# Start-up path of batch 0: halved first load of x, layer-norm statistics and normalisation shared between the Scalar and Vector engines, rope transposes moved to another PSUM buffer, and waits on weight loads regrouped

A Trainium2 kernel in raw Bass, reviewed for correctness before it was run.

## The reference

~~~python
import numpy as np
import jax
import jax.numpy as jnp
def _softmax(x, axis=-1):
    return jax.nn.softmax(x, axis=axis)
def _gelu(x):
    return jax.nn.gelu(x, approximate=True)
def _silu(x):
    return jax.nn.silu(x)
def _sigmoid(x):
    return jax.nn.sigmoid(x)
def _layernorm(x, axis=-1, eps=1e-05):
    m = jnp.mean(x, axis=axis, keepdims=True)
    v = jnp.var(x, axis=axis, keepdims=True)
    return (x - m) / jnp.sqrt(v + eps)
def _scatter_add(tgt, idx, src, axis=0):
    return tgt.at[idx].add(src)
def _segment_sum(src, seg, n):
    return jax.ops.segment_sum(src, seg, n)
kernel_name = 'mk_adaln_d1_jaxref_r4_bd0e4c'
def setup_inputs(seed: int=0):
    np.random.seed(seed)
    _w = jnp.asarray
    def _L0_attn_setup():
        import jax, jax.numpy as jnp
        import numpy as np
        B, S, D = (4, 1024, 256)
        H = 8
        DK = D // H
        DV = D // H
        KLEPE = 5
        ROPE_BASE = 10000.0
        def rotate_half(x):
            x1, x2 = jnp.split(x, 2, axis=-1)
            return jnp.concatenate([-x2, x1], axis=-1)
        def rope_sin_cos(seq_len, dim):
            inv_freq = 1.0 / ROPE_BASE ** (jnp.arange(0, dim, 2, dtype=jnp.float32) / dim)
            freqs = jnp.arange(seq_len, dtype=jnp.float32)[:, None] * inv_freq[None, :]
            emb = jnp.concatenate([freqs, freqs], axis=-1)
            return (jnp.sin(emb), jnp.cos(emb))
        def mala_attn(q, k, v):
            sin, cos = rope_sin_cos(q.shape[1], q.shape[-1])
            sin, cos = (sin[None, :, None, :], cos[None, :, None, :])
            q = q * cos + rotate_half(q) * sin
            k = k * cos + rotate_half(k) * sin
            scale = q.shape[-1] ** (-0.5)
            seq_len = q.shape[1]
            kv = jnp.einsum('bshd,bshe->bhde', k, v)
            ksum = k.sum(axis=1)
            vsum = v.sum(axis=1)
            num = jnp.einsum('bshd,bhde->bshe', q, kv) * scale + vsum[:, None, :, :]
            den = jnp.einsum('bshd,bhd->bsh', q, ksum) * scale + seq_len
            return num / den[..., None]
        def lepe_conv(v, w, b):
            Bb, Ss = (v.shape[0], v.shape[1])
            x = v.transpose(0, 2, 3, 1).reshape(Bb, H * DV, Ss)
            y = jax.lax.conv_general_dilated(x, w, window_strides=(1,), padding=[(KLEPE // 2, KLEPE // 2)], dimension_numbers=('NCH', 'OIH', 'NCH'), feature_group_count=H * DV)
            y = y + b[None, :, None]
            return y.reshape(Bb, H, DV, Ss).transpose(0, 3, 1, 2)
        key = jax.random.key(seed)
        ks = jax.random.split(key, 8)
        w = 0.02
        return {'hidden_states': jax.random.normal(ks[0], (B, S, D), dtype=jnp.float32), 'Wq': jax.random.normal(ks[1], (D, D), dtype=jnp.float32) * w, 'Wk': jax.random.normal(ks[2], (D, D), dtype=jnp.float32) * w, 'Wv': jax.random.normal(ks[3], (D, D), dtype=jnp.float32) * w, 'Wg': jax.random.normal(ks[4], (D, D), dtype=jnp.float32) * w, 'Wo': jax.random.normal(ks[5], (D, D), dtype=jnp.float32) * w, 'lepe_w': jax.random.normal(ks[6], (D, 1, KLEPE), dtype=jnp.float32) * 0.1, 'lepe_b': jnp.zeros((D,), dtype=jnp.float32)}
    _L0_attn_in = _L0_attn_setup()
    def _L0_ffn_setup():
        import jax, jax.numpy as jnp
        import numpy as np
        H = 256
        E = 32
        I = 128
        TOP_K = 6
        IS = 256
        NORM_MIN = 1e-12
        B, S = (2, 256)
        key = jax.random.key(seed)
        ks = jax.random.split(key, 8)
        sc = 0.02
        return {'hidden_states': jax.random.normal(ks[0], (B, S, H), jnp.float32), 'router_weight': jax.random.normal(ks[1], (E, H), jnp.float32) * sc, 'e_score_bias': jnp.zeros((E,), jnp.float32), 'gate_up_proj': jax.random.normal(ks[2], (E, 2 * I, H), jnp.float32) * sc, 'down_proj': jax.random.normal(ks[3], (E, H, I), jnp.float32) * sc, 'shared_gate_w': jax.random.normal(ks[4], (IS, H), jnp.float32) * sc, 'shared_up_w': jax.random.normal(ks[5], (IS, H), jnp.float32) * sc, 'shared_down_w': jax.random.normal(ks[6], (H, IS), jnp.float32) * sc}
    _L0_ffn_in = _L0_ffn_setup()
    _L0_c = _w((lambda *s: np.random.randn(*s).astype(np.float32) * 0.05)(4, 256))
    _L0_wmod = _w((lambda *s: np.random.randn(*s).astype(np.float32) * 0.05)(256, 6 * 256) * 256 ** (-0.5))
    _d = {'L0_attn_hidden_states': _L0_attn_in['hidden_states'], 'L0_attn_Wq': _L0_attn_in['Wq'], 'L0_attn_Wk': _L0_attn_in['Wk'], 'L0_attn_Wv': _L0_attn_in['Wv'], 'L0_attn_Wg': _L0_attn_in['Wg'], 'L0_attn_Wo': _L0_attn_in['Wo'], 'L0_attn_lepe_w': _L0_attn_in['lepe_w'], 'L0_attn_lepe_b': _L0_attn_in['lepe_b'], 'L0_ffn_router_weight': _L0_ffn_in['router_weight'], 'L0_ffn_e_score_bias': _L0_ffn_in['e_score_bias'], 'L0_ffn_gate_up_proj': _L0_ffn_in['gate_up_proj'], 'L0_ffn_down_proj': _L0_ffn_in['down_proj'], 'L0_ffn_shared_gate_w': _L0_ffn_in['shared_gate_w'], 'L0_ffn_shared_up_w': _L0_ffn_in['shared_up_w'], 'L0_ffn_shared_down_w': _L0_ffn_in['shared_down_w'], 'L0_c': _L0_c, 'L0_wmod': _L0_wmod}
    _x0 = _d['L0_attn_hidden_states']
    _d['L0_attn_hidden_states'] = jax.random.normal(jax.random.fold_in(jax.random.key(seed), 1), (4, 1024, 256), dtype=_x0.dtype)
    del _x0
    return _d
def reference(L0_attn_hidden_states, L0_attn_Wq, L0_attn_Wk, L0_attn_Wv, L0_attn_Wg, L0_attn_Wo, L0_attn_lepe_w, L0_attn_lepe_b, L0_ffn_router_weight, L0_ffn_e_score_bias, L0_ffn_gate_up_proj, L0_ffn_down_proj, L0_ffn_shared_gate_w, L0_ffn_shared_up_w, L0_ffn_shared_down_w, L0_c, L0_wmod):
    def _L0_attn_ref(hidden_states, Wq, Wk, Wv, Wg, Wo, lepe_w, lepe_b):
        import jax, jax.numpy as jnp
        import numpy as np
        B, S, D = (4, 1024, 256)
        H = 8
        DK = D // H
        DV = D // H
        KLEPE = 5
        ROPE_BASE = 10000.0
        def rotate_half(x):
            x1, x2 = jnp.split(x, 2, axis=-1)
            return jnp.concatenate([-x2, x1], axis=-1)
        def rope_sin_cos(seq_len, dim):
            inv_freq = 1.0 / ROPE_BASE ** (jnp.arange(0, dim, 2, dtype=jnp.float32) / dim)
            freqs = jnp.arange(seq_len, dtype=jnp.float32)[:, None] * inv_freq[None, :]
            emb = jnp.concatenate([freqs, freqs], axis=-1)
            return (jnp.sin(emb), jnp.cos(emb))
        def mala_attn(q, k, v):
            sin, cos = rope_sin_cos(q.shape[1], q.shape[-1])
            sin, cos = (sin[None, :, None, :], cos[None, :, None, :])
            q = q * cos + rotate_half(q) * sin
            k = k * cos + rotate_half(k) * sin
            scale = q.shape[-1] ** (-0.5)
            seq_len = q.shape[1]
            kv = jnp.einsum('bshd,bshe->bhde', k, v)
            ksum = k.sum(axis=1)
            vsum = v.sum(axis=1)
            num = jnp.einsum('bshd,bhde->bshe', q, kv) * scale + vsum[:, None, :, :]
            den = jnp.einsum('bshd,bhd->bsh', q, ksum) * scale + seq_len
            return num / den[..., None]
        def lepe_conv(v, w, b):
            Bb, Ss = (v.shape[0], v.shape[1])
            x = v.transpose(0, 2, 3, 1).reshape(Bb, H * DV, Ss)
            y = jax.lax.conv_general_dilated(x, w, window_strides=(1,), padding=[(KLEPE // 2, KLEPE // 2)], dimension_numbers=('NCH', 'OIH', 'NCH'), feature_group_count=H * DV)
            y = y + b[None, :, None]
            return y.reshape(Bb, H, DV, Ss).transpose(0, 3, 1, 2)
        Bb, Ss, _ = hidden_states.shape
        q = (hidden_states @ Wq.T).reshape(Bb, Ss, H, DK)
        k = (hidden_states @ Wk.T).reshape(Bb, Ss, H, DK)
        v = (hidden_states @ Wv.T).reshape(Bb, Ss, H, DV)
        o_gate = hidden_states @ Wg.T
        o = mala_attn(q, k, v) + lepe_conv(v, lepe_w, lepe_b)
        o = o.reshape(Bb, Ss, H * DV) * o_gate
        return o @ Wo.T
    def _L0_ffn_ref(hidden_states, router_weight, e_score_bias, gate_up_proj, down_proj, shared_gate_w, shared_up_w, shared_down_w):
        import jax, jax.numpy as jnp
        import numpy as np
        H = 256
        E = 32
        I = 128
        TOP_K = 6
        IS = 256
        NORM_MIN = 1e-12
        B, S = (2, 256)
        b, s, h = hidden_states.shape
        x = hidden_states.reshape(-1, h)
        T = x.shape[0]
        shared_out = jax.nn.silu(x @ shared_gate_w.T) * (x @ shared_up_w.T) @ shared_down_w.T
        xf = x.astype(jnp.float32)
        router_logits = xf @ router_weight.T
        routing_weights = jax.nn.softmax(router_logits, axis=-1)
        corrected = routing_weights + e_score_bias
        _, top_idx = jax.lax.top_k(corrected, TOP_K)
        top_w = jnp.take_along_axis(routing_weights, top_idx, axis=-1)
        top_w = top_w / jnp.clip(top_w.sum(axis=-1, keepdims=True), NORM_MIN)
        top_w = top_w.astype(x.dtype)
        combine = jnp.zeros((T, E), x.dtype).at[jnp.arange(T)[:, None], top_idx].add(top_w)
        gu = jnp.einsum('th,eih->tei', x, gate_up_proj)
        gate, up = jnp.split(gu, 2, axis=-1)
        hmid = jax.nn.silu(gate) * up
        y = jnp.einsum('tei,ehi->teh', hmid, down_proj)
        out = jnp.einsum('teh,te->th', y, combine) + shared_out
        return out.reshape(b, s, h)
    x = L0_attn_hidden_states
    mod = (_silu(L0_c) @ L0_wmod).reshape(L0_c.shape[0], 6, 1, -1)
    sa, ca, ga, sb, cb, gb = (mod[:, 0], mod[:, 1], mod[:, 2], mod[:, 3], mod[:, 4], mod[:, 5])
    ga = (2 * (ga >= 0) - 1) * jnp.maximum(jnp.abs(ga), 0.25)
    gb = (2 * (gb >= 0) - 1) * jnp.maximum(jnp.abs(gb), 0.25)
    h = _layernorm(x, axis=-1) * (1 + ca) + sa
    x = x + ga * _L0_attn_ref(h, L0_attn_Wq, L0_attn_Wk, L0_attn_Wv, L0_attn_Wg, L0_attn_Wo, L0_attn_lepe_w, L0_attn_lepe_b)
    h = _layernorm(x, axis=-1) * (1 + cb) + sb
    x = x + gb * _L0_ffn_ref(h, L0_ffn_router_weight, L0_ffn_e_score_bias, L0_ffn_gate_up_proj, L0_ffn_down_proj, L0_ffn_shared_gate_w, L0_ffn_shared_up_w, L0_ffn_shared_down_w)
    return x
_drawn_inputs = setup_inputs
def setup_inputs(seed=0):
    import zlib
    import numpy as np
    out = dict(_drawn_inputs(seed))
    spreads = {'L0_attn_lepe_b': (0.0, 0.8), 'L0_ffn_e_score_bias': (0.0, 0.8)}
    factors = {'L0_attn_Wq': 8.0,
     'L0_attn_Wk': 8.0,
     'L0_attn_Wv': 8.0,
     'L0_attn_Wg': 8.0,
     'L0_attn_Wo': 8.0,
     'L0_attn_lepe_w': 8.0,
     'L0_ffn_router_weight': 8.0,
     'L0_ffn_gate_up_proj': 8.0,
     'L0_ffn_down_proj': 8.0,
     'L0_ffn_shared_gate_w': 8.0,
     'L0_ffn_shared_up_w': 8.0,
     'L0_ffn_shared_down_w': 8.0,
     'L0_c': 8.0,
     'L0_wmod': 8.0}
    for name, (base, spread) in spreads.items():
        noise = np.random.default_rng([zlib.crc32(name.encode()), seed]).standard_normal(out[name].shape)
        drawn = base * np.exp(spread * noise) if base else spread * noise
        out[name] = jnp.asarray(drawn.astype(out[name].dtype))
    for name, factor in factors.items():
        out[name] = (out[name] * factor).astype(out[name].dtype)
    return out
~~~

## The kernel before

This version passed the check below.

Parts that the change does not touch are left out, as marked.

~~~python
from contextlib import ExitStack
import numpy as np
import concourse.bass as bass
from concourse import mybir
F32 = mybir.dt.float32
I32 = mybir.dt.int32
U32 = mybir.dt.uint32
ALU = mybir.AluOpType
ACT = mybir.ActivationFunctionType
AX_X = mybir.AxisListType.X
PE, DVE, ACTE = mybir.EngineType.PE, mybir.EngineType.DVE, mybir.EngineType.Activation
P = 128
B, S, D = 4, 1024, 256
H, DK = 8, 32
HW = DK // 2
C = D // P
HC = H // C
VW = P + 2
TILES = S // P
HALF = 512
HALVES = S // HALF
TPH = HALF // P
PAIRS = TILES // 2
T = B * S
NT = T // P
TAPS = 5
PAD = TAPS // 2
E, I, TOPK = 32, 128, 6
WCOLS = C * 2 * I + D
DOWN = C * 2 * I
MOD = 6 * D
EPS = 1e-5
GATE_MIN = 0.25
NORM_MIN = 1e-12
SENTINEL, MARK = -3e38, -2e38
RSQRT_SEED = float(0x5F3759DF)
ROW = D + 2 * E
REGION = T + P
BLOCKS = T * TOPK // P + E
OUT_ROWS = TOPK * T
BUF = 8
ROUNDS = BLOCKS // BUF
FIN = 4
AHEAD = 16
BY_DVE, BY_PE = [0, 1, 2, 3], [4, 5]
EVERY = 3
LAPS = 2
UNROLL = LAPS * BUF
PART = TPH
PARTS = NT // PART
ORDER = [0, 1, PARTS - 2, PARTS - 1] + list(range(2, PARTS - 2))
BEFORE = 4
LAST = list(range(BEFORE, PARTS))
TAIL = [i for pair in zip(LAST, range(BEFORE)) for i in pair]
FULL = (T - S) * TOPK // P - E
assert FULL == BLOCKS // 2 and FULL % UNROLL == 0
def adaln_block_kernel(nc, x, w_q, w_k, w_v, w_g, w_o, lepe_w, lepe_b, w_router, e_bias, w_experts,
                       w_sg, w_su, w_sd, c_t, w_mod, rope_dim, consts, rank_consts, out):
    ctx = ExitStack()
    with ctx:
        def sb(name, shape, dt=F32):
            return ctx.enter_context(nc.sbuf_tensor(name, shape, dt))
        def psum(name, shape):
            return ctx.enter_context(nc.psum_tensor(name, shape, F32))
        def sem(name):
            return ctx.enter_context(nc.semaphore(name))
        rows = nc.dram_tensor("expert_rows", ((E + 1) * REGION, ROW), F32, kind="Internal").ap()
        h2_cols = nc.dram_tensor("h2_cols", (PARTS - 2, P, C, HALF), F32, kind="Internal").ap()
        outs = nc.dram_tensor("expert_outs", (OUT_ROWS, D), F32, kind="Internal").ap()
# ... lines 70 to 95 left out
        ARENA = 40448
# ... lines 97 to 124 left out
        EARLY = at[0] // WCOLS
# ... lines 126 to 167 left out
        FIRST_AT, SECOND_AT = [0, 0, 1, 3], 2
# ... lines 169 to 193 left out
        ring_at = at[0]
        xb = take(BUF, ROW)
        hrow_even = take(TILES, ROW, overlay=ring_at)
        assert BUF == TILES
        at[0] = max(at[0], ring_at + 2 * C * HALF)
        hrows = [hrow_even, hrow_odd]
        LATE_AT = h1_at - C * HALF
        LATE = E - LATE_AT // WCOLS
        late = [take(C, HALF, overlay=LATE_AT + i * C * HALF) for i in range(3)]
        after_rows = [take(C, HALF, overlay=hrow_at + i * C * HALF) for i in range(2)]
        tail_in = [take(C, HALF) for _ in range(2)]
        shared_in = ([late[2], late[1]] + [h2t[:, :, hf * HALF:(hf + 1) * HALF] for hf in range(HALVES)]
                     + after_rows + tail_in)
        mid = ([late[0], late[2]] + [take(C, HALF, overlay=h2_at + i * C * HALF) for i in range(2)] * 2
               + [take(C, HALF, overlay=ring_at + i * C * HALF) for i in range(2)])
        rope_rows = take(2, TILES, HW)
        slots_i = [sb(f"slot_i{n}", [P, TILES, TOPK], U32) for n in range(2)]
        spare_v, spare_a = sb("spare_v", [P, 1]), sb("spare_a", [P, 4])
        s_spare = sem("s_spare_zeroed")
        dest = sb("dest", [P, BUF], U32)
        s_w_mod, s_w_proj, s_w = sem("s_modulation_in"), sem("s_projections_in"), sem("s_weights_in")
        s_x_first, s_x_rest = sem("s_x_first_in"), sem("s_x_rest_in")
        s_stored = sem("s_padding_block_and_h2_stored")
        s_scat = [sem(f"s_rows_scattered{b}") for b in range(B)]
        s_pad = sem("s_padding_written")
        s_wall = sem("s_experts_in")
        s_shared_in = sem("s_shared_weights_in")
        s_h2p = [sem(f"s_h2_part_in{i}") for i in range(PARTS)]
        s_out = sem("s_out_written")
        s_cond, s_mod_sums, s_cond_spread = sem("s_condition_silu"), sem("s_modulation_summed"), sem("s_condition_spread")
        s_mod_row, s_bcol = sem("s_mod_rows"), sem("s_mod_columns")
        s_rs = sem("s_inverse_roots")
        s_pad_row = sem("s_pad_row")
        s_link = sem("s_dve_link")
        s_means = [sem("s_means1"), sem("s_means2")]
        s_squares = [sem("s_squares1"), sem("s_squares2")]
        s_xhat = sem("s_xhat")
        s_tr = sem("s_transposed")
        s_h1 = sem("s_h1_copied")
        s_kvt, s_kvc = sem("s_v_turned"), sem("s_v_copied")
        s_ropet, s_rope = sem("s_rope_turned"), sem("s_rope_copied")
        s_qkp, s_vp, s_gp = sem("s_qk_projected"), sem("s_vt_projected"), sem("s_g_projected")
        s_qk, s_qkread, s_vt, s_g = sem("s_qk_rotated"), sem("s_qk_read"), sem("s_vt_copied"), sem("s_g_copied")
# ... lines 237 to 265 left out
        s_y, s_yc = sem("s_down"), sem("s_down_weighted")
        s_dest = sem("s_dest")
        s_put = [sem(f"s_outputs_put{i}") for i in range(BUF)]
        s_fin = [sem(f"s_outputs_in{i}") for i in range(PARTS)]
        s_fin_pe = [sem(f"s_outputs_in_for_tensor{i}") for i in range(PARTS)]
        s_acc, s_read, s_res = sem("s_planes_summed"), sem("s_planes_read"), sem("s_result")
        summed = [ps_narrow, ps_kv]
        block = ctx.enter_context(nc.Block())
        x_v = x.rearrange("b (t p) d -> b p t d", p=P)
        out_v = out.rearrange("b (t p) d -> p (b t) d", p=P)
        GATES = 2 * D
        MOD_LOADS = [(ct, c_t), (wmod[:, :, 0:GATES], w_mod[:, :, 0:GATES])]
        PROJ_LOADS = [(cst[:], consts), (wq, w_q), (wk, w_k), (rdim, rope_dim), (wv, w_v), (wg, w_g),
                      (wmod[:, :, GATES:], w_mod[:, :, GATES:])]
        LOADS = [(rcst[:], rank_consts), (wo, w_o), (lw, lepe_w), (lb, lepe_b), (wr, w_router), (ebias, e_bias)]
        SHARED_LOADS = [(wsg, w_sg), (wsu, w_su), (wsd, w_sd)]
        WAIT_MOD, WAIT_PROJ, WAIT_W = 16 * len(MOD_LOADS), 16 * len(PROJ_LOADS), 16 * len(LOADS)
        def rounds(engine, body):
            body(0, True, False, True)
            for b in range(1, B - 1):
                body(b, True, True, True)
            body(B - 1, True, True, False)
            body(B, False, True, False)
        def expert_of(engine, j):
            return nc.values_load(table[0:1, 0, bass.ds(j, 1)], engines=(engine,), min_val=0, max_val=E - 1,
                                  skip_runtime_bounds_check_because="the table's experts are kept under E when it is made")
        @block.sync
        def _(sp):
            sp.dma_start(x2[:, 0:TILES, :], x_v[0]).then_inc(s_x_first, 16)
            for dst, src in MOD_LOADS:
                sp.dma_start(dst, src).then_inc(s_w_mod, 16)
            for dst, src in PROJ_LOADS:
                sp.dma_start(dst, src).then_inc(s_w_proj, 16)
            for dst, src in LOADS:
                sp.dma_start(dst, src).then_inc(s_w, 16)
            for b in range(1, B):
                sp.dma_start(x2[:, b * TILES:(b + 1) * TILES, :], x_v[b]).then_inc(s_x_rest, 16)
            sp.wait_ge(s_pad_row, 1)
            sp.dma_start(rows[E * REGION:E * REGION + P, :], pad_row[:]).then_inc(s_stored, 16)
            def keep_h2(b):
                sp.wait_ge(s_h2t, (b + 1) * PAIRS)
                for hf in range(HALVES):
                    sp.dma_start(h2_cols[b * HALVES + hf], h2t[:, :, hf * HALF:(hf + 1) * HALF]).then_inc(s_stored, 16)
            for dst, src in SHARED_LOADS:
                sp.dma_start(dst, src).then_inc(s_shared_in, 16)
            def load_h2(i):
# ... lines 312 to 328 left out
            def write_padding(e):
                first = sp.value_load(pad_at[0:1, e:e + 1], min_val=0, max_val=E * REGION - P)
                sp.dma_start(rows[bass.ds(first, P), :], pad_row[:]).then_inc(s_pad, 16)
            def load_blocks(g, first_round):
                for u in range(BUF):
# ... lines 334 to 338 left out
            HALFWAY = FULL // BUF
            PADS = 4
# ... lines 341 to 364 left out
            for n in range(PARTS):
# ... lines 366 to 368 left out
                for k in BY_PE + BY_DVE:
                    sp.dma_start(fin[n % FIN][k], outs[k * T + first:k * T + first + PART * P, :].rearrange(
                        "(t p) d -> p t d", p=P)).then_inc(s_fin_pe[n] if k in BY_PE else s_fin[n], 16)
        @block.gpsimd
        def _(pool):
# ... lines 374 to 380 left out
            for b in range(B):
                pool.wait_ge(s_slot, b + 2)
                pool.wait_ge(s_hrow, 1 + (b + 1) * PAIRS)
                for n in range(TILES * TOPK if b < B - 1 else AHEAD):
                    scatter_row(b, n)
            for j in range(BLOCKS):
                u = j % BUF
                pool.wait_ge(s_dest, j + 1)
                pool.wait_ge(s_yc, j + 1)
                nc.gpsimd.indirect_dma_start(outs, bass.IndirectOffsetOnAxis(ap=dest[:, u:u + 1], axis=0),
                                             yb[:, u, :], None, bounds_check=last_out,
                                             oob_is_err=False).then_inc(s_put[u], 16)
                n = AHEAD + j // EVERY
                if j % EVERY == EVERY - 1 and n < TILES * TOPK:
                    scatter_row(B - 1, n)
        @block.scalar
        def _(act):
            act.wait_ge(s_spare, 1)
            act.wait_ge(s_w_mod, WAIT_MOD)
            nc.scalar.activation(sc, ct, ACT.Silu).then_inc(s_cond, 1)
            def alone(n):
                nc.scalar.copy(spare_a[:, n:n + 1], spare_a[:, 3:4])
            def norm_sums(norm, b, dump):
                at_norm = slice(SECOND_AT * TILES, (SECOND_AT + 1) * TILES) if norm else slice(
                    FIRST_AT[b] * TILES, (FIRST_AT[b] + 1) * TILES)
                neg_mean, squares = neg_means[:, at_norm], sq[:, at_norm]
                for t in range(TILES):
                    if norm == 1 and t % TPH == 0:
                        act.wait_ge(s_x2, b * HALVES + t // TPH + 1)
                        alone(t // TPH)
                    elif t == 0:
                        alone(0)
                    last = nc.scalar.activation(dump[:, t:t + 1, :], x2[:, b * TILES + t:b * TILES + t + 1, :], ACT.Identity,
                                                scale=-1.0 / D, accum_out=neg_mean[:, t:t + 1])
                last.then_inc(s_means[norm], 1)
                act.wait_ge(s_means[norm], b + 1)
                alone(2)
                for t in range(TILES):
                    last = nc.scalar.activation(dump[:, t:t + 1, :], x2[:, b * TILES + t:b * TILES + t + 1, :], ACT.Square,
                                                bias=neg_mean[:, t:t + 1], accum_out=squares[:, t:t + 1])
                last.then_inc(s_squares[norm], 1)
            def shared_silu(i):
                act.wait_ge(s_sg, i + 1)
                nc.scalar.activation(mid[i], ps_wide[:, 0], ACT.Silu).then_inc(s_sgs, 1)
            def first_norm(b):
                act.wait_ge(s_rs, b + 1)
                act.wait_ge(s_qk, b * 4)
                scaled(xhat, b, FIRST_AT[b], s_xhat)
            def second_norm(b):
                act.wait_ge(s_rs, b + 3)
                scaled(h2, b, SECOND_AT, s_xhat2)
            def scaled(to, b, at_norm, done):
                for t in range(TILES):
                    col = slice(at_norm * TILES + t, at_norm * TILES + t + 1)
                    last = nc.scalar.activation(to[:, t:t + 1, :], x2[:, b * TILES + t:b * TILES + t + 1, :], ACT.Identity,
                                                bias=shifts[:, col], scale=rs_y[:, col])
                    if t % 2:
                        last.then_inc(done, 1)
            act.wait_ge(s_x_first, 16)
            norm_sums(0, 0, lepe_rows)
            first_norm(0)
            def body(b, front, back, follows):
                def copy_h1(b, p):
                    act.wait_ge(s_tr, b * PAIRS + p + 1)
                    for c in range(C):
                        last = nc.scalar.activation(h1t[:, c, p * 2 * P:(p + 1) * 2 * P],
                                                    ps_narrow[:, p % 2, c * 2 * P:(c + 1) * 2 * P], ACT.Identity,
                                                    bias=mod_col[:, c, b:b + 1], scale=mod_col[:, C + c, b:b + 1])
                    last.then_inc(s_h1, 1)
                def copy_v(hf):
                    act.wait_ge(s_kvt, b * HALVES + hf + 1)
                    src = ps_kv[:] if b else ps_wide[:, hf]
                    nc.scalar.copy(v_sb[:, hf * TPH:(hf + 1) * TPH, :, 0:P],
                                   src.rearrange("p a (t c n) -> p (a t) c n", c=C, n=P)).then_inc(s_kvc, 1)
                def copy_vt(hf, slot):
                    act.wait_ge(s_vp, b * HALVES + hf + 1)
                    for c in range(C):
                        last = nc.scalar.activation(vt[:, c, PAD + hf * HALF:PAD + (hf + 1) * HALF], ps_wide[:, slot, c],
                                                    ACT.Identity, accum_out=vsum_h[:, c, hf:hf + 1])
                    last.then_inc(s_vt, 1)
                def copy_g(hf, slot):
                    act.wait_ge(s_gp, b * HALVES + hf + 1)
                    nc.scalar.copy(gt[:, :, hf * HALF:(hf + 1) * HALF], ps_wide[:, slot]).then_inc(s_g, 1)
                if isinstance(b, int) and b == 0:
                    act.wait_ge(s_ropet, 1)
                    for i in range(2):
                        last = nc.scalar.copy(rope_rows[:, i], ps_wide[:, i].rearrange("p a (t n) -> p (a t) n", n=P)[:, :, 0:HW])
                    last.then_inc(s_rope, 1)
                    act.wait_ge(s_bcol, 1)
                    for p in range(PAIRS):
                        copy_h1(0, p)
                    nc.scalar.activation(spare_a[:, 1:2], spare_a[:, 3:4], ACT.Exp)
                a = b - 1
                def first_tap():
                    act.wait_ge(s_vt, b * HALVES + HALVES)
                    for c in range(C):
                        last = nc.scalar.activation(lepe[:, c], vt[:, c, 0:S], ACT.Identity, bias=lb[:, c:c + 1],
                                                    scale=lw[:, c, 0:1])
                    last.then_inc(s_tap, 1)
                def copy_h2(p):
                    if p == 0:
                        act.wait_ge(s_stored, 16 + a * (16 * HALVES))
                        act.wait_ge(s_bcol, 2)
                    act.wait_ge(s_tr2, a * PAIRS + p + 1)
                    for c in range(C):
                        last = nc.scalar.activation(h2t[:, c, p * 2 * P:(p + 1) * 2 * P],
                                                    ps_narrow[:, p % 2, c * 2 * P:(c + 1) * 2 * P], ACT.Identity,
                                                    bias=mod_col[:, 2 * C + c, a:a + 1], scale=mod_col[:, 3 * C + c, a:a + 1])
                    last.then_inc(s_h2t, 1)
                def exponentials():
                    act.wait_ge(s_lgm, b)
                    nc.scalar.activation(prob, logit, ACT.Exp).then_inc(s_exp, 1)
                def copy_rows(p):
                    if p == 0 and a >= 2:
                        act.wait_ge(s_scat[a - 2], 16 * TILES * TOPK)
                    act.wait_ge(s_rowt, a * PAIRS + p + 1)
                    nc.scalar.copy(hrows[a % 2][:, 2 * p:2 * p + 2, 0:D],
                                   ps_narrow[:, (p + 1) % 2].rearrange("p (t d) -> p t d", d=D)).then_inc(s_hrow, 1)
# ... lines 499 to 504 left out
                if back:
                    act.wait_ge(s_squares[0], min(b + 2, B))
                    norm_sums(1, a, h2)
                if not front:
# ... lines 509 to 521 left out
                if follows and not back:
                    act.wait_ge(s_x_rest, 16 * (B - 1))
                    norm_sums(0, 1, hrow_even[:, :, 0:D])
                    first_tap()
                    act.wait_ge(s_squares[0], 2)
                    norm_sums(0, 2, hrow_even[:, :, 0:D])
                if back:
# ... lines 529 to 560 left out
            def copy_block(j, u, early):
                act.wait_ge(s_xbt, j + 1)
                if not early:
                    act.wait_ge(s_gu, j - 1)
                nc.scalar.copy(xbt[:, u % 2, :], ps_narrow[:, u % 2, 0:C * P]).then_inc(s_xbc, 1)
            def silu(j, u, early):
                act.wait_ge(s_gu, j + 1)
                if not early:
                    act.wait_ge(s_hm, j - 1)
                nc.scalar.activation(hsil[:, u % 2, :], ps_wide[:, 0, u % 2, 0:P], ACT.Silu).then_inc(s_hs, 1)
            def copy_weights(j, u, early):
                e = expert_of(ACTE, j)
                if not early:
                    act.wait_ge(s_gu, j - 3)
                nc.scalar.copy(wgu[:, u % 4:u % 4 + 1, :], wall[:, bass.ds(e, 1), 0:DOWN]).then_inc(s_wgu, 1)
            def steps(g, first, last):
                for u in range(UNROLL):
# ... lines 578 to 583 left out
            G = BLOCKS // UNROLL
# ... lines 585 to 596 left out
            def put_out(n):
                act.wait_ge(s_res, n + 1)
                tiles = slice(ORDER[TAIL[n]] * PART, (ORDER[TAIL[n]] + 1) * PART)
                act.dma_start(out_v[:, tiles, :], x2[:, tiles, :]).then_inc(s_out, 16)
            for i in LAST[0:2]:
                shared_silu(i)
# ... lines 603 to 609 left out
                put_out(n)
            act.wait_ge(s_out, 16 * PARTS)
        @block.tensor
        def _(pe):
            mm = nc.tensor.matmul
            pe.wait_ge(s_w_mod, WAIT_MOD)
            pe.wait_ge(s_cond, 1)
            for m in range(2 * C):
                for c in range(C):
                    last = mm(ps_narrow[:, 0, m * B:(m + 1) * B], wmod[:, c, m * P:(m + 1) * P], sc[:, c, :],
                              start=(c == 0), stop=(c == C - 1))
            last.then_inc(s_mod_sums, 1)
            pe.wait_ge(s_w_proj, WAIT_PROJ)
            for i in range(2):
                for t in range(TILES):
                    last = nc.tensor.transpose(ps_wide[:, i, t // TPH, (t % TPH) * P:(t % TPH + 1) * P],
                                               rdim[:, i, t * P:(t + 1) * P], ident)
            last.then_inc(s_ropet, 1)
            def mod_rows(b):
                if b:
                    pe.wait_ge(s_mod_row, b)
                else:
                    pe.wait_ge(s_cond_spread, 1)
                for n, gate in enumerate((2, 5)):
                    for c in range(C):
                        last = mm(ps_kv[:, n, 0:D], sc_b[:, c * B + b, :], wmod[:, c, gate * D:(gate + 1) * D],
                                  start=(c == 0), stop=(c == C - 1))
                last.then_inc(s_mod_sums, 1)
            def second_columns():
                for m in range(2 * C):
                    for c in range(C):
                        first = 3 * D + m * P
                        last = mm(ps_narrow[:, 1, m * B:(m + 1) * B], wmod[:, c, first:first + P], sc[:, c, :],
                                  start=(c == 0), stop=(c == C - 1))
                last.then_inc(s_mod_sums, 1)
# ... lines 645 to 700 left out
            def body(b, front, back, follows):
                a = b - 1
                def turn(src, ready, done, first, p):
                    pe.wait_ge(ready, first + p + 1)
                    for i in range(2):
# ... lines 706 to 717 left out
                def turn_h2(p):
                    if p >= 2:
                        pe.wait_ge(s_h2t, a * PAIRS + p - 1)
                    elif front:
                        pe.wait_ge(s_h1, b * PAIRS + 3 + p)
                    turn(h2, s_xhat2, s_tr2, a * PAIRS, p)
                def turn_rows(p):
                    if p == 1:
                        pe.wait_ge(s_lgm, b)
                    elif p >= 2:
                        pe.wait_ge(s_hrow, 1 + a * PAIRS + p - 1)
                    for i in range(2):
                        tok = slice((2 * p + i) * P, (2 * p + i + 1) * P)
# ... lines 731 to 747 left out
                def among_logits(w, rhs, hf, slot, done):
                    for i in range(PAIRS):
                        m, c = i // C, i % C
                        wide = mm(ps_wide[:, slot, m], w[:, c, m * P:(m + 1) * P], rhs[:, c, hf * HALF:(hf + 1) * HALF],
                                  start=(c == 0), stop=(c == C - 1))
                        pe.wait_ge(s_h2t, a * PAIRS + PAIRS)
                        for t in (2 * i, 2 * i + 1):
                            for d in range(C):
# ... lines 756 to 766 left out
                def rank():
                    pe.wait_ge(s_mask, b)
                    pe.wait_ge(s_hrow, 1 + a * PAIRS + 3)
                    mm(ps_narrow[:, 1, 0:TILES * E], before, mask, start=True, stop=False)
                    mm(ps_narrow[:, 1, 0:TILES * E], ones, seen[:, 0:TILES, :], start=False, stop=True).then_inc(s_rank, 1)
# ... lines 772 to 774 left out
                def broadcast(hf):
                    for m in range(C):
                        last = mm(ps_wide[:, hf, m], head_rows[:, m * P:(m + 1) * P],
                                  rden_x[:, hf * TPH:(hf + 1) * TPH, :], start=True, stop=True)
                    last.then_inc(s_rdb, 1)
                def turn_next(p):
                    if p == 0 and back:
                        pe.wait_ge(s_hrow, 1 + a * PAIRS + 4)
                    if p == 1:
                        pe.wait_ge(s_taken, b + 1)
                        if first:
                            pe.wait_ge(s_bcol, 2)
                    if p >= 2:
                        pe.wait_ge(s_h1, (b + 1) * PAIRS + p - 1)
                    turn(xhat, s_xhat, s_tr, (b + 1) * PAIRS, p)
                first = b == 0
                hurry, tabled = front and back, front and back and not follows
                if front:
                    if first:
                        pe.wait_ge(s_bcol, 1)
                        for p in range(PAIRS):
                            if p >= 2:
                                pe.wait_ge(s_h1, p - 1)
                            turn(xhat, s_xhat, s_tr, 0, p)
                    pe.wait_ge(s_h1, b * PAIRS + 2)
                    if first:
                        pe.wait_ge(s_rope, 1)
                    else:
                        pe.wait_ge(s_x2, b * HALVES - 1)
                    project(wq, h1t, 0, 0, s_qkp)
                    if not first:
                        pe.wait_ge(s_x2, b * HALVES)
                    project_rows(wk, h1t, 0, 1, s_qkp)
                    if first:
                        mod_rows(0)
                    pe.wait_ge(s_qkread, b * 4 + 1)
                    project(wv, h1t, 0, 0, s_vp)
                    pe.wait_ge(s_h1, b * PAIRS + 4)
                    pe.wait_ge(s_qkread, b * 4 + 2)
                    project(wv, h1t, 1, 1, s_vp)
                    if first:
                        mod_rows(1)
# ... lines 817 to 868 left out
                if front:
# ... lines 870 to 897 left out
                    pe.wait_ge(s_rden, b + 1)
                    nc.tensor.transpose(ps_wide[:, 0, 1, 0:P], rden, ident).then_inc(s_rdt, 1)
                    if follows:
                        turn_next(0)
# ... lines 902 to 960 left out
            G = BLOCKS // UNROLL
# ... lines 962 to 998 left out
        def _(dve):
            v = nc.vector
            linked = [0]
            def link(ins):
                ins.then_inc(s_link, 1)
                linked[0] += 1
                dve.wait_ge(s_link, linked[0])
            def alone():
                v.memset(spare_v[:], 0.0)
            def inverse_roots(lo, hi):
                both = slice(lo * TILES, hi * TILES)
                var, y, tmp = rs_v[:, both], rs_y[:, both], rs_t[:, both]
                link(v.tensor_scalar(var, sq[:, both], 1.0 / D, EPS, ALU.mult, ALU.add))
                link(v.tensor_scalar(y.bitcast(I32), var.bitcast(I32), -0.5, RSQRT_SEED, ALU.mult, ALU.add))
                for _ in range(3):
                    link(v.tensor_tensor(tmp, y, y, ALU.mult))
                    link(v.scalar_tensor_tensor(tmp, tmp, -0.5, var, ALU.mult, ALU.mult))
                    link(v.scalar_tensor_tensor(y, tmp, 1.5, y, ALU.add, ALU.mult))
                v.tensor_tensor(shifts[:, both], neg_means[:, both], y, ALU.mult).then_inc(s_rs, 1)
            v.memset(spare_a[:], 0.0).then_inc(s_spare, 1)
            link(v.memset(pad_row[:], 0.0))
            v.memset(seen[:, 0, :], 0.0)
            link(v.memset(not_first, 1.0))
            v.memset(not_first[:, :, 0:1], 0.0)
            v.memset(score[:, :, E:E + 2], SENTINEL).then_inc(s_slot, 1)
            v.memset(rden, 0.0).then_inc(s_taken, 1)
            v.memset(vt[:, :, 0:PAD], 0.0)
            v.memset(vt[:, :, PAD + S:PAD + S + PAD], 0.0)
            v.memset(v_sb[:, :, :, P:VW], 1.0).then_inc(s_hrow, 1)
            dve.wait_ge(s_squares[0], 1)
            inverse_roots(0, 1)
            dve.wait_ge(s_cond, 1)
            v.tensor_copy(sc_b, sc.rearrange("p c b -> p (c b)")[:, :, None].to_broadcast([P, C * B, P])).then_inc(s_cond_spread, 1)
            dve.wait_ge(s_mod_sums, 1)
            v.tensor_copy(mod_col[:, 0:C, :], ps_narrow[:, 0, 0:C * B].rearrange("p (m b) -> p m b", b=B))
            v.tensor_scalar(mod_col[:, C:2 * C, :], ps_narrow[:, 0, C * B:2 * C * B].rearrange("p (m b) -> p m b", b=B),
                            1.0, None, ALU.add).then_inc(s_bcol, 1)
            dve.wait_ge(s_w, WAIT_W)
            v.tensor_scalar(pad_row[:, D + E:ROW], pad_no.to_broadcast([P, E]), float(OUT_ROWS - T), None,
                            ALU.add).then_inc(s_pad_row, 1)
            v.tensor_scalar(tok, tok0, -float(T), None, ALU.add)
            dve.wait_ge(s_w_proj, WAIT_PROJ)
            def mod_rows(b):
                dve.wait_ge(s_mod_sums, b + 2)
                for i in range(2):
                    src = ps_kv[:, i, 0:D]
                    size, sign = gate_tmp[:, 0, :], gate_tmp[:, 1, :]
                    link(v.tensor_copy(sign, src))
                    link(v.scalar_tensor_tensor(size, sign, -1.0, sign, ALU.mult, ALU.max))
                    v.tensor_scalar(size, size, GATE_MIN, None, ALU.max)
                    link(v.tensor_scalar(sign, sign, 0.0, 2.0, ALU.is_ge, ALU.mult))
                    last = v.scalar_tensor_tensor(mod_row[:, b, i, :], sign, -1.0, size, ALU.add, ALU.mult)
                    if i:
                        last.then_inc(s_mod_row, 1)
                    else:
                        link(last)
            def second_columns():
                dve.wait_ge(s_mod_sums, B + 2)
                sums = ps_narrow[:, 1, 0:2 * C * B].rearrange("p (m b) -> p m b", b=B)
                v.tensor_copy(mod_col[:, 2 * C:3 * C, :], sums[:, 0:C])
                v.tensor_scalar(mod_col[:, 3 * C:4 * C, :], sums[:, C:2 * C], 1.0, None, ALU.add).then_inc(s_bcol, 1)
            def gate_of(n):
                return mod_row[:, n * PART // TILES, 1:2, :].to_broadcast([P, PART, D])
# ... lines 1062 to 1071 left out
            def body(b, front, back, follows):
# ... lines 1073 to 1085 left out
                def rotate(hf, slot, n):
# ... lines 1087 to 1091 left out
                    else:
                        dve.wait_ge(s_tr, b * PAIRS + PAIRS)
                    if not is_q:
                        rotate_rows(hf, slot, n)
# ... lines 1096 to 1109 left out
                def softmax():
                    dve.wait_ge(s_lg, b)
                    lg = ps_narrow[:, 0, 0:TILES * E].rearrange("p (t e) -> p t e", e=E)
                    link(v.tensor_reduce(mx, lg, AX_X, ALU.max))
                    v.tensor_tensor(logit, lg, mx[:, :, None].to_broadcast(wide), ALU.subtract).then_inc(s_lgm, 1)
                def choose():
                    dve.wait_ge(s_exp, b)
# ... lines 1117 to 1137 left out
                def take_ranks():
                    dve.wait_ge(s_rank, b)
                    v.tensor_tensor(comb, ps_narrow[:, 1, 0:TILES * E].rearrange("p (t e) -> p t e", e=E),
                                    base1[:, None, :].to_broadcast(wide), ALU.add).then_inc(s_taken, 1)
                    dve.wait_ge(s_taken, b + 1)
                    link(v.tensor_tensor(comb, comb, mask, ALU.mult))
                def slots():
# ... lines 1145 to 1159 left out
                    link(v.scalar_tensor_tensor(hrow[:, :, D + E:ROW], planes, float(T), tok[:, :, None].to_broadcast(wide),
                                                ALU.mult, ALU.add))
                    v.tensor_scalar(tok, tok, float(S), None, ALU.add).then_inc(s_slot, 1)
                def convolve(taps):
                    for j in taps:
# ... lines 1165 to 1182 left out
                def spread_rden():
                    dve.wait_ge(s_rdt, b + 1)
                    v.tensor_tensor(rden_x, ps_wide[0:TILES * H, 0, 1:2, 0:P].to_broadcast([TILES * H, TILES, P]),
                                    tile_mask[:, :, None].to_broadcast([TILES * H, TILES, P]), ALU.mult).then_inc(s_rdx, 1)
                def gate_o(hf):
                    cols = slice(hf * HALF, (hf + 1) * HALF)
# ... lines 1189 to 1196 left out
                        dve.wait_ge(s_g, b * HALVES + HALVES)
                    v.tensor_tensor(num[:, hf], num[:, hf], gt[:, :, cols], ALU.mult).then_inc(s_o, 1)
                def gate_projection():
                    v.tensor_tensor(wo_g, wo, mod_row[:, b:b + 1, 0, :].to_broadcast([P, C, D]), ALU.mult).then_inc(s_wg, 1)
                def sum_v():
                    dve.wait_ge(s_tap, b + 1)
                    v.tensor_tensor(vsum, vsum_h[:, :, 0], vsum_h[:, :, 1], ALU.add).then_inc(s_vsum, 1)
                wide = [P, TILES, E]
                first = b == 0
                hurry, tabled = front and back, front and back and not follows
                if first:
                    rotate(0, 0, 1)
                    rotate(0, 1, 2)
                    mod_rows(0)
                    mod_rows(1)
                    rotate(1, 1, 3)
                    rotate(1, 0, 4)
                    mod_rows(2)
                    mod_rows(3)
                    second_columns()
                    gate_projection()
                    sum_v()
                    convolve(range(1, 2))
                    mask_kv()
                    dve.wait_ge(s_squares[0], 2)
                    inverse_roots(0, 1)
                    invert_den()
# ... lines 1224 to 1226 left out
                elif hurry:
                    rotate(0, 0, 1)
                    rotate(0, 1, 2)
                    dve.wait_ge(s_squares[1], b)
                    if follows:
                        dve.wait_ge(s_squares[0], b + 2)
                    inverse_roots(SECOND_AT - (b == 1), SECOND_AT + 1 + (b == 2))
                    gate_projection()
# ... lines 1235 to 1248 left out
                else:
                    shared_mid(0)
                    dve.wait_ge(s_squares[1], b)
                    inverse_roots(SECOND_AT, SECOND_AT + 1)
                    shared_add(0)
# ... lines 1254 to 1296 left out
            def make_table(late_half, ps):
# ... lines 1298 to 1303 left out
                link(v.scalar_tensor_tensor(tab_f[:, 2, :], f_e, float(REGION), tab_f[:, 1, :], ALU.mult, ALU.add))
                v.tensor_scalar(table[:, 1, to], tab_f[:, 2, :], float(E * REGION), None, ALU.min).then_inc(s_table, 1)
            rounds(dve, body)
            def middle(j, u, early):
# ... lines 1308 to 1329 left out
            G = BLOCKS // UNROLL
# ... lines 1331 to 1364 left out
def kernel(**inputs):
# ... lines 1366 to 1380 left out
    rope_dim = np.ascontiguousarray(np.tile(cos_sin.transpose(2, 0, 1), (H, 1, 1)))
# ... lines 1382 to 1412 left out
    args = [nc.dram_tensor(name, a.shape, mybir.dt.from_np(a.dtype), kind="ExternalInput").ap() for name, a in arrays.items()]
    out = nc.dram_tensor("out", (B, S, D), F32, kind="ExternalOutput").ap()
# ... lines 1415 to 1418 left out
~~~

## The change

The change shortens the lead-in before the first projection. The first batch of x arrives as two half loads: the Scalar engine normalises the first four tiles, while the Vector engine takes the other four with `bn_stats`/`bn_aggr` and writes their `xhat` itself. The rope tables are turned from only their first 16 partitions into 256 columns of `ps_kv`, between the early h1 turns. The gate columns of the modulation weight get their own semaphore, and waits on late constants move behind the first rotations.

~~~diff
--- before.py
+++ after.py
@@ -206,14 +206,16 @@
                      + after_rows + tail_in)
         mid = ([late[0], late[2]] + [take(C, HALF, overlay=h2_at + i * C * HALF) for i in range(2)] * 2
                + [take(C, HALF, overlay=ring_at + i * C * HALF) for i in range(2)])
         rope_rows = take(2, TILES, HW)
+        moments, mean_var = take(TPH, 6), take(TPH, 2)
         slots_i = [sb(f"slot_i{n}", [P, TILES, TOPK], U32) for n in range(2)]
         spare_v, spare_a = sb("spare_v", [P, 1]), sb("spare_a", [P, 4])
         s_spare = sem("s_spare_zeroed")
         dest = sb("dest", [P, BUF], U32)
         s_w_mod, s_w_proj, s_w = sem("s_modulation_in"), sem("s_projections_in"), sem("s_weights_in")
-        s_x_first, s_x_rest = sem("s_x_first_in"), sem("s_x_rest_in")
+        s_x_first, s_x_rest = [sem(f"s_x_first_in{hf}") for hf in range(HALVES)], sem("s_x_rest_in")
+        s_w_gates, s_xhat_v = sem("s_gates_in"), sem("s_xhat_by_vector")
         s_stored = sem("s_padding_block_and_h2_stored")
         s_scat = [sem(f"s_rows_scattered{b}") for b in range(B)]
         s_pad = sem("s_padding_written")
         s_wall = sem("s_experts_in")
@@ -274,10 +276,9 @@
         x_v = x.rearrange("b (t p) d -> b p t d", p=P)
         out_v = out.rearrange("b (t p) d -> p (b t) d", p=P)
         GATES = 2 * D
         MOD_LOADS = [(ct, c_t), (wmod[:, :, 0:GATES], w_mod[:, :, 0:GATES])]
-        PROJ_LOADS = [(cst[:], consts), (wq, w_q), (wk, w_k), (rdim, rope_dim), (wv, w_v), (wg, w_g),
-                      (wmod[:, :, GATES:], w_mod[:, :, GATES:])]
+        PROJ_LOADS = [(cst[:], consts), (wq, w_q), (wk, w_k), (rdim, rope_dim), (wv, w_v), (wg, w_g)]
         LOADS = [(rcst[:], rank_consts), (wo, w_o), (lw, lepe_w), (lb, lepe_b), (wr, w_router), (ebias, e_bias)]
         SHARED_LOADS = [(wsg, w_sg), (wsu, w_su), (wsd, w_sd)]
         WAIT_MOD, WAIT_PROJ, WAIT_W = 16 * len(MOD_LOADS), 16 * len(PROJ_LOADS), 16 * len(LOADS)
         def rounds(engine, body):
@@ -290,13 +291,15 @@
             return nc.values_load(table[0:1, 0, bass.ds(j, 1)], engines=(engine,), min_val=0, max_val=E - 1,
                                   skip_runtime_bounds_check_because="the table's experts are kept under E when it is made")
         @block.sync
         def _(sp):
-            sp.dma_start(x2[:, 0:TILES, :], x_v[0]).then_inc(s_x_first, 16)
+            for hf in range(HALVES):
+                sp.dma_start(x2[:, hf * TPH:(hf + 1) * TPH, :], x_v[0][:, hf * TPH:(hf + 1) * TPH, :]).then_inc(s_x_first[hf], 16)
             for dst, src in MOD_LOADS:
                 sp.dma_start(dst, src).then_inc(s_w_mod, 16)
             for dst, src in PROJ_LOADS:
                 sp.dma_start(dst, src).then_inc(s_w_proj, 16)
+            sp.dma_start(wmod[:, :, GATES:], w_mod[:, :, GATES:]).then_inc(s_w_gates, 16)
             for dst, src in LOADS:
                 sp.dma_start(dst, src).then_inc(s_w, 16)
             for b in range(1, B):
                 sp.dma_start(x2[:, b * TILES:(b + 1) * TILES, :], x_v[b]).then_inc(s_x_rest, 16)
@@ -395,10 +398,9 @@
                     scatter_row(B - 1, n)
         @block.scalar
         def _(act):
             act.wait_ge(s_spare, 1)
-            act.wait_ge(s_w_mod, WAIT_MOD)
-            nc.scalar.activation(sc, ct, ACT.Silu).then_inc(s_cond, 1)
+            nc.scalar.activation(spare_a[:, 1:2], spare_a[:, 3:4], ACT.Silu)
             def alone(n):
                 nc.scalar.copy(spare_a[:, n:n + 1], spare_a[:, 3:4])
             def norm_sums(norm, b, dump):
                 at_norm = slice(SECOND_AT * TILES, (SECOND_AT + 1) * TILES) if norm else slice(
@@ -435,11 +437,28 @@
                     last = nc.scalar.activation(to[:, t:t + 1, :], x2[:, b * TILES + t:b * TILES + t + 1, :], ACT.Identity,
                                                 bias=shifts[:, col], scale=rs_y[:, col])
                     if t % 2:
                         last.then_inc(done, 1)
-            act.wait_ge(s_x_first, 16)
-            norm_sums(0, 0, lepe_rows)
-            first_norm(0)
+            act.wait_ge(s_x_first[0], 16)
+            alone(0)
+            for t in range(TPH):
+                last = nc.scalar.activation(lepe_rows[:, t:t + 1, :], x2[:, t:t + 1, :], ACT.Identity,
+                                            scale=-1.0 / D, accum_out=neg_means[:, t:t + 1])
+            last.then_inc(s_means[0], 1)
+            act.wait_ge(s_means[0], 1)
+            alone(2)
+            for t in range(TPH):
+                last = nc.scalar.activation(lepe_rows[:, t:t + 1, :], x2[:, t:t + 1, :], ACT.Square,
+                                            bias=neg_means[:, t:t + 1], accum_out=sq[:, t:t + 1])
+            last.then_inc(s_squares[0], 1)
+            act.wait_ge(s_w_mod, WAIT_MOD)
+            nc.scalar.activation(sc, ct, ACT.Silu).then_inc(s_cond, 1)
+            act.wait_ge(s_rs, 1)
+            for t in range(TPH):
+                last = nc.scalar.activation(xhat[:, t:t + 1, :], x2[:, t:t + 1, :], ACT.Identity,
+                                            bias=shifts[:, t:t + 1], scale=rs_y[:, t:t + 1])
+                if t % 2:
+                    last.then_inc(s_xhat, 1 if t == 1 else PAIRS - 1)
             def body(b, front, back, follows):
                 def copy_h1(b, p):
                     act.wait_ge(s_tr, b * PAIRS + p + 1)
                     for c in range(C):
@@ -460,16 +479,16 @@
                     last.then_inc(s_vt, 1)
                 def copy_g(hf, slot):
                     act.wait_ge(s_gp, b * HALVES + hf + 1)
                     nc.scalar.copy(gt[:, :, hf * HALF:(hf + 1) * HALF], ps_wide[:, slot]).then_inc(s_g, 1)
-                if isinstance(b, int) and b == 0:
+                if b == 0:
+                    act.wait_ge(s_bcol, 1)
+                    copy_h1(0, 0)
+                    copy_h1(0, 1)
                     act.wait_ge(s_ropet, 1)
-                    for i in range(2):
-                        last = nc.scalar.copy(rope_rows[:, i], ps_wide[:, i].rearrange("p a (t n) -> p (a t) n", n=P)[:, :, 0:HW])
-                    last.then_inc(s_rope, 1)
-                    act.wait_ge(s_bcol, 1)
-                    for p in range(PAIRS):
-                        copy_h1(0, p)
+                    nc.scalar.copy(rope_rows.rearrange("p i t n -> p (i t n)"), ps_kv[:, 0, 0:2 * TILES * HW]).then_inc(s_rope, 1)
+                    copy_h1(0, 2)
+                    copy_h1(0, 3)
                     nc.scalar.activation(spare_a[:, 1:2], spare_a[:, 3:4], ACT.Exp)
                 a = b - 1
                 def first_tap():
                     act.wait_ge(s_vt, b * HALVES + HALVES)
@@ -618,18 +637,14 @@
                 for c in range(C):
                     last = mm(ps_narrow[:, 0, m * B:(m + 1) * B], wmod[:, c, m * P:(m + 1) * P], sc[:, c, :],
                               start=(c == 0), stop=(c == C - 1))
             last.then_inc(s_mod_sums, 1)
-            pe.wait_ge(s_w_proj, WAIT_PROJ)
-            for i in range(2):
-                for t in range(TILES):
-                    last = nc.tensor.transpose(ps_wide[:, i, t // TPH, (t % TPH) * P:(t % TPH + 1) * P],
-                                               rdim[:, i, t * P:(t + 1) * P], ident)
-            last.then_inc(s_ropet, 1)
             def mod_rows(b):
                 if b:
                     pe.wait_ge(s_mod_row, b)
                 else:
+                    pe.wait_ge(s_rope, 1)
+                    pe.wait_ge(s_w_gates, 16)
                     pe.wait_ge(s_cond_spread, 1)
                 for n, gate in enumerate((2, 5)):
                     for c in range(C):
                         last = mm(ps_kv[:, n, 0:D], sc_b[:, c * B + b, :], wmod[:, c, gate * D:(gate + 1) * D],
@@ -791,16 +806,23 @@
                 hurry, tabled = front and back, front and back and not follows
                 if front:
                     if first:
                         pe.wait_ge(s_bcol, 1)
-                        for p in range(PAIRS):
-                            if p >= 2:
-                                pe.wait_ge(s_h1, p - 1)
+                        pe.wait_ge(s_w_proj, WAIT_PROJ)
+                        turn(xhat, s_xhat, s_tr, 0, 0)
+                        turn(xhat, s_xhat, s_tr, 0, 1)
+                        for i in range(2):
+                            for t in range(TILES):
+                                at_col = (i * TILES + t) * HW
+                                last = nc.tensor.transpose(ps_kv[:, 0, at_col:at_col + HW], rdim[0:HW, i, t * P:(t + 1) * P],
+                                                           ident[0:HW, 0:HW])
+                        last.then_inc(s_ropet, 1)
+                        pe.wait_ge(s_xhat_v, 1)
+                        for p in range(2, PAIRS):
+                            pe.wait_ge(s_h1, p - 1)
                             turn(xhat, s_xhat, s_tr, 0, p)
                     pe.wait_ge(s_h1, b * PAIRS + 2)
-                    if first:
-                        pe.wait_ge(s_rope, 1)
-                    else:
+                    if not first:
                         pe.wait_ge(s_x2, b * HALVES - 1)
                     project(wq, h1t, 0, 0, s_qkp)
                     if not first:
                         pe.wait_ge(s_x2, b * HALVES)
@@ -1024,21 +1046,30 @@
             v.memset(rden, 0.0).then_inc(s_taken, 1)
             v.memset(vt[:, :, 0:PAD], 0.0)
             v.memset(vt[:, :, PAD + S:PAD + S + PAD], 0.0)
             v.memset(v_sb[:, :, :, P:VW], 1.0).then_inc(s_hrow, 1)
+            dve.wait_ge(s_x_first[1], 16)
+            for t in range(TPH):
+                last = v.bn_stats(moments[:, t, :], x2[:, TPH + t, :])
+            link(last)
+            for t in range(TPH):
+                last = v.bn_aggr(mean_var[:, t, :], moments[:, t, :])
+            link(last)
+            v.tensor_scalar(neg_means[:, TPH:TILES, None], mean_var[:, :, 0:1], -1.0, None, ALU.mult)
+            link(v.tensor_scalar(sq[:, TPH:TILES, None], mean_var[:, :, 1:2], float(D), None, ALU.mult))
             dve.wait_ge(s_squares[0], 1)
             inverse_roots(0, 1)
+            dve.wait_ge(s_rs, 1)
+            for t in range(TPH, TILES):
+                last = v.tensor_scalar(xhat[:, t:t + 1, :], x2[:, t:t + 1, :], rs_y[:, t:t + 1], shifts[:, t:t + 1],
+                                       ALU.mult, ALU.add)
+            last.then_inc(s_xhat_v, 1)
             dve.wait_ge(s_cond, 1)
             v.tensor_copy(sc_b, sc.rearrange("p c b -> p (c b)")[:, :, None].to_broadcast([P, C * B, P])).then_inc(s_cond_spread, 1)
             dve.wait_ge(s_mod_sums, 1)
             v.tensor_copy(mod_col[:, 0:C, :], ps_narrow[:, 0, 0:C * B].rearrange("p (m b) -> p m b", b=B))
             v.tensor_scalar(mod_col[:, C:2 * C, :], ps_narrow[:, 0, C * B:2 * C * B].rearrange("p (m b) -> p m b", b=B),
                             1.0, None, ALU.add).then_inc(s_bcol, 1)
-            dve.wait_ge(s_w, WAIT_W)
-            v.tensor_scalar(pad_row[:, D + E:ROW], pad_no.to_broadcast([P, E]), float(OUT_ROWS - T), None,
-                            ALU.add).then_inc(s_pad_row, 1)
-            v.tensor_scalar(tok, tok0, -float(T), None, ALU.add)
-            dve.wait_ge(s_w_proj, WAIT_PROJ)
             def mod_rows(b):
                 dve.wait_ge(s_mod_sums, b + 2)
                 for i in range(2):
                     src = ps_kv[:, i, 0:D]
@@ -1205,9 +1236,14 @@
                 first = b == 0
                 hurry, tabled = front and back, front and back and not follows
                 if first:
                     rotate(0, 0, 1)
+                    dve.wait_ge(s_rope, 1)
                     rotate(0, 1, 2)
+                    dve.wait_ge(s_w, WAIT_W)
+                    v.tensor_scalar(pad_row[:, D + E:ROW], pad_no.to_broadcast([P, E]), float(OUT_ROWS - T), None,
+                                    ALU.add).then_inc(s_pad_row, 1)
+                    v.tensor_scalar(tok, tok0, -float(T), None, ALU.add)
                     mod_rows(0)
                     mod_rows(1)
                     rotate(1, 1, 3)
                     rotate(1, 0, 4)
~~~

## The check

The check is the build for the chip, then a run in the instruction-level simulator with its race detector on. The run must end, and the outputs must be finite and agree with the reference within bounds. The ways it can end:

A. it passes
B. a data race: two accesses to the same memory (SBUF, PSUM or DRAM) that nothing orders, a PSUM bank conflict among them
C. a semaphore race: a wait that different increments can meet, or an increment or clear that is not ordered with a wait and can change what the wait sees
D. deadlock or hang: instructions wait on each other for ever, whether the build finds the cycle, the simulator stops, or the run times out
E. NaN or inf turns up in an output or on the way
F. wrong values: finite, but they differ from the reference by more than the check allows
G. a read of memory that was never written or still holds another tile's data, or an access out of bounds
H. the build refuses the kernel: no space, an operand or instruction that the hardware rules do not allow, or a check of the builder such as low-precision accumulation
I. the chip stops the program with an error

## The review, before the run

**Statistics of batch 0.** The Scalar engine fills columns 0–3 of `neg_means` and `sq` after `s_x_first[0]`. The Vector engine fills columns 4–7 after `s_x_first[1]`. `bn_aggr` gives a population variance, and the kernel stores `var * D`. `inverse_roots` multiplies by `1.0 / D` and adds `EPS`, so both halves mean the same thing.
- The `bn_stats` → `bn_aggr` → `tensor_scalar` chain has a `link(last)` at each step.
- The `neg_means` write is unlinked, but the linked `sq` write after it covers it. `mod_rows` already uses this pattern for `size`.
- `dve.wait_ge(s_squares[0], 1)` orders the Scalar half before `inverse_roots(0, 1)`.

**xhat.** Both engines write disjoint tiles after `s_rs` reaches 1; the Vector engine waits on its own increment before it reads `shifts`.
- `s_xhat` goes to 1 at t=1 and to 1+3=4 at t=3, so the total is still `PAIRS` and `(b+1)*PAIRS` holds for later batches.
- `turn` for p=2 and p=3 would find `s_xhat` already at 4, but `pe.wait_ge(s_xhat_v, 1)` stands before them.
- The increment by 3 on a compute instruction is unusual. The Trainium skill's overview speaks of compute semaphores stepping by 1. Nothing shown makes a larger step illegal, but it is a small build risk.

**Reuse of statistics for batch 1.** `FIRST_AT[1]` is also 0, so the Scalar engine later overwrites columns the Vector engine wrote. It waited for `s_rs` first, after the Vector engine's writes and reads. The second `inverse_roots(0, 1)` waits for `s_squares[0]` at 2.

**Rope tables.** `rope_dim` tiles 16 rows H times, so `rdim[0:HW]` carries all the data. Each transpose is [16,128] to [128,16] with `ident[0:HW, 0:HW]`. 2·8·16 = 256 columns fit bank 0 of `ps_kv`, in the (i t n) order the flat copy expects.
- The tensor engine writes, `s_ropet` releases the Scalar copy, and `pe.wait_ge(s_rope, 1)` in `mod_rows(0)` guards the reuse.
- `ps_wide` no longer holds rope data, so dropping the wait before `project(wq…)` is right.
- The Vector engine gets `dve.wait_ge(s_rope, 1)` before the k rotation, `rotate(0, 1, 2)`.

**Dropped `s_w_proj` wait on Vector.** `rdim` is read in `rotate` only after a projection. The tensor engine waited `WAIT_PROJ` before that, so the order is transitive. `WAIT_PROJ` follows the shorter list.

**Gate columns.** The first matmuls use columns 0:512 only, exactly `GATES`. `mod_rows(0)` waits `s_w_gates`, and later gate reads and `second_columns` follow it in program order.

**Moved `s_w` wait.** This deserves the least trust. `first_tap` on the Scalar engine reads `lw` and `lb` and shows no `s_w` wait of its own. Previously any `s_qkread` implied `s_w`; now the first two do not. The tensor engine's `mod_rows(1)` waits `s_mod_row` at 1, which comes after the Vector engine's `s_w` wait. Any later tensor signal restores the order, such as `s_kvt` for `copy_v` or `s_gp` for `copy_g`. The first `copy_g` should precede the long `norm_sums(0, 1, …)` and `first_tap`, but the lines are not shown.
- `pad_no` and `tok0` still sit behind `s_w`.

**Deadlock.** The Scalar engine raises `s_cond` before waiting on `s_rs`. The Vector engine raises `s_rs` and `s_xhat_v` before waiting on `s_cond`. The tensor engine's `s_ropet` comes before turn 2, and the Scalar rope copy comes after h1 copies 0 and 1, so turns 2 and 3 proceed. The sync queue's wait on `s_pad_row` comes after every load this path needs. No cycle.

**PSUM banks.** Turns 0 and 1 wait for `s_bcol`, and turns 2 and 3 for `s_h1` at 1 and 2, so `ps_narrow` is safe.

**Space.** `moments` and `mean_var` add 32 floats per partition to an arena whose fill is not visible. Three extra semaphores are harmless.

Chances: A 79%, B 7%, C 1%, D 2%, E 1%, F 2%, G 2%, H 5%, I 1%.

Forecast: A

## The result

The version passed the check. It also gave the right result on a Trainium2 chip.

## Which parts matter

Each of these was run through the same check:

- the change without its part at lines 632 to 802 (from `pe.wait_ge(s_cond_spread, 1)`) of the kernel before: failed with a data race ("RaceCondition: Single-core race (core 0) / READ(cst) without proper synchronization with prior op WRITE(cst) that updates s_projections_in to 16, but this READ only waited on s_projections_in >= 0. The prior op is SDMA packets on HWDGE queue of SP (qSPDynamicHW) engines 0,1,2,3,4,5,6,7,8,9,10,11,12,13,14,15 (#4 on engine 0). / Prior Instruction I-56 :  SP DMACopy out=[dt.float32@cst_set:[[524, 128], [1, 524]]] in=[dt.float32@consts_set:[[524, 128], [1, 524]]] queue=qSPDynamicHW mode=Copy oob_is_err=True cce_op=AluOpType.bypass single_packet=False ant_dge")
- the change without its part at lines 1028 to 1210 (from `dve.wait_ge(s_squares[0], 1)`) of the kernel before: read memory that it had not written, or went out of bounds ("RuntimeError: Attempt to read data for sbuf tensor arena (id: 17) accessed memory that's partially uninitialized")

## Why

The riskiest place is the Tensor engine's start, where the early `pe.wait_ge(s_w_proj, WAIT_PROJ)` is removed. The new version puts the same wait inside `if first:`, just before `turn(xhat, s_xhat, s_tr, 0, 0)`.

A run decides that this is needed. Without the part from `pe.wait_ge(s_cond_spread, 1)` on, the check reported "READ(cst) without proper synchronization", with the read having "only waited on s_projections_in >= 0". In that run the old wait stays deleted and the new one is missing. The message does not name the reader; the identity used by the first turns is the likely one.

The left-out part also held the rope transposes and the two new waits in `mod_rows`. The run therefore does not test those separately.

The statistics of batch 0 now have two writers. The Scalar engine's loops run over `range(TPH)`, so it fills only columns 0–3 of `neg_means` and `sq`. The Vector engine must fill `TPH:TILES` before `inverse_roots(0, 1)`, which reads all eight. Leaving out the Vector part gave "accessed memory that's partially uninitialized", which fits that read. In the full change, program order and `link` order the Vector half, and `dve.wait_ge(s_squares[0], 1)` orders the Scalar half.

The scale agrees too: `mean_var[:, :, 1:2]` times `float(D)` is later multiplied by `1.0 / D`. That the variance is the population one is supported only by the passing values.

The count of `s_xhat` still ends at 1 + (`PAIRS` − 1) = 4 for batch 0, so later waits from `(b + 1) * PAIRS` keep their meaning. Had the second increment stayed at 1, the total would be 2. Turn 2 waits for 3, and the Scalar engine would stop in `copy_h1(0, 2)` before it could raise more, which is a hang (not run).

Because `s_xhat` reaches 4 without the Vector engine's tiles, it no longer covers turns 2 and 3, and `pe.wait_ge(s_xhat_v, 1)` states that order directly. The Tensor engine's earlier `pe.wait_ge(s_bcol, 1)` is met by a Vector instruction that follows those writes in program order, so the new wait may not be the only thing that orders them (not run).

The rope tables pass through `ps_kv[:, 0]`. The Tensor engine raises `s_ropet`, the Scalar engine copies and raises `s_rope`, and `mod_rows(0)` waits for `s_rope` before writing that bank again. The columns `(i * TILES + t) * HW` give the layout of `rope_rows`, 256 in all.

The Tensor engine no longer waits for `s_rope` before projecting. The two h1 copies that `project(wq…)` waits for come before the rope copy, so they do not cover it. Hence `dve.wait_ge(s_rope, 1)` before `rotate(0, 1, 2)`. Dropping it would most likely leave the read of `rope_rows` unordered (not run; parts of `rotate` are left out).

The gate columns moved to `s_w_gates`, awaited in full at 16 by `mod_rows(0)`. `WAIT_PROJ` is computed from the list, so the shorter list cannot leave a stale threshold.

The evidence does not settle which hidden signal orders the read of `lw` and `lb` in `first_tap` after the Vector engine's wait on `s_w` moved. The detector found nothing there.

## On a chip

This version also gave the right result on a Trainium2 chip, so the increment by 3 and the small transposes worked there in that run. The Trainium skill's VectorE page reports stale same-engine reads without a semaphore on silicon, and here `link` and `dve.wait_ge(s_rs, 1)` stand in those places. One right chip result does not show every timing; nothing shown covers repeated runs.

## The review in hindsight

The forecast was right. What decided it was tracing each signal that the change split or moved: `s_xhat` "to 1+3=4", `s_xhat_v` before turns 2 and 3, `s_rope` around `ps_kv`, and the two writers of `sq` before `inverse_roots`. The run without the Vector part agrees with that last step.

There is one real gap. The review used the Tensor engine's `WAIT_PROJ` wait only to justify the wait dropped on the Vector engine ("The tensor engine waited `WAIT_PROJ` before that, so the order is transitive"). It did not ask which first Tensor reads the moved wait itself must precede. The removed lines showed `ident` used right after the old wait, and the run without the Tensor part failed on a read of `cst`, so this was a load-bearing line that the review did not close.

Its doubt about `first_tap` and `s_w` was fair and marked as resting on lines left out; the pass shows that the detector found no fault there. The increment by 3, held as a small build risk, was accepted.

## What to carry to other kernels

When a wait on a constant load is moved later, list every first reader on that engine, shared constants such as an identity included, and check that the new place precedes them all; here the move without its new wait was a data race. When one engine's statistics loop is cut in half, check that another writer fills the remaining columns before the full-width read; here leaving that writer out was an uninitialised read. Give DMAs that are in flight together and awaited separately a semaphore each, as the two halves of x have: the Trainium skill's DMA page says that a count shared by two DMAs in flight can be met before the first has landed.
